# GpSimd gather loop: a scratch buffer, a semaphore and a paced run of memsets between pairs of gathers

A Trainium2 kernel in raw Bass, reviewed for correctness before it was run.

## The reference

~~~python
import numpy as np
import jax
import jax.numpy as jnp
def _softmax(x, axis=-1):
    return jax.nn.softmax(x, axis=axis)
def _gelu(x):
    return jax.nn.gelu(x, approximate=True)
def _silu(x):
    return jax.nn.silu(x)
def _sigmoid(x):
    return jax.nn.sigmoid(x)
def _layernorm(x, axis=-1, eps=1e-05):
    m = jnp.mean(x, axis=axis, keepdims=True)
    v = jnp.var(x, axis=axis, keepdims=True)
    return (x - m) / jnp.sqrt(v + eps)
def _scatter_add(tgt, idx, src, axis=0):
    return tgt.at[idx].add(src)
def _segment_sum(src, seg, n):
    return jax.ops.segment_sum(src, seg, n)
kernel_name = 'mk_metaformer_d1_conv_nchw128_r2_2fcd9e'
def setup_inputs(seed: int=0):
    np.random.seed(seed)
    _w = jnp.asarray
    def _rec_inputs():
        import jax
        import jax.numpy as jnp
        _gk = jax.random.key(seed)
        x = -0.0005207 + 1.001 * jax.random.normal(jax.random.fold_in(_gk, 1), (4, 64, 32, 32), jnp.float32)
        return x
    x = _rec_inputs()
    def _L0_conv_setup():
        import jax, jax.numpy as jnp
        import numpy as np
        BN_EPS = 1e-05
        def conv2d(x, w, b, s, p):
            out = jax.lax.conv_general_dilated(x, w, (s, s), [(p, p), (p, p)], dimension_numbers=('NCHW', 'OIHW', 'NCHW'))
            return out + b[None, :, None, None]
        def deform_conv2d(x, offset, mask, weight, s, p):
            B, C, H, W = x.shape
            O, _, k, _ = weight.shape
            T = k * k
            Ho, Wo = (offset.shape[2], offset.shape[3])
            off = offset.reshape(B, T, 2, Ho, Wo)
            ii = jnp.repeat(jnp.arange(k), k).astype(x.dtype)
            jj = jnp.tile(jnp.arange(k), k).astype(x.dtype)
            base_y = (jnp.arange(Ho) * s - p).astype(x.dtype)
            base_x = (jnp.arange(Wo) * s - p).astype(x.dtype)
            py = base_y[None, None, :, None] + ii[None, :, None, None] + off[:, :, 0]
            px = base_x[None, None, None, :] + jj[None, :, None, None] + off[:, :, 1]
            y0 = jnp.floor(py)
            x0 = jnp.floor(px)
            ly = py - y0
            lx = px - x0
            y0i = y0.astype(jnp.int32)
            x0i = x0.astype(jnp.int32)
            x_flat = x.reshape(B, C, H * W)
            def gather(yy, xx):
                valid = ((yy >= 0) & (yy < H) & (xx >= 0) & (xx < W)).astype(x.dtype)
                idx = jnp.clip(yy, 0, H - 1) * W + jnp.clip(xx, 0, W - 1)
                idx_f = jnp.broadcast_to(idx.reshape(B, 1, -1), (B, C, T * Ho * Wo))
                g = jnp.take_along_axis(x_flat, idx_f, axis=2).reshape(B, C, T, Ho, Wo)
                return g * valid[:, None]
            val = ((1 - ly) * (1 - lx))[:, None] * gather(y0i, x0i) + ((1 - ly) * lx)[:, None] * gather(y0i, x0i + 1) + (ly * (1 - lx))[:, None] * gather(y0i + 1, x0i) + (ly * lx)[:, None] * gather(y0i + 1, x0i + 1)
            val = val * mask[:, None]
            w_flat = weight.reshape(O, C, T)
            return jnp.einsum('bcthw,oct->bohw', val, w_flat)
        key = jax.random.key(seed)
        ks = jax.random.split(key, 8)
        B, C1, C2, H, W, k = (4, 64, 64, 32, 32, 3)
        fan_in = C1 * k * k
        return {'x': jax.random.normal(ks[0], (B, C1, H, W), jnp.float32), 'offset_w': 0.01 * jax.random.normal(ks[1], (2 * k * k, C1, k, k), jnp.float32), 'offset_b': jnp.zeros((2 * k * k,), jnp.float32), 'mask_w': 0.01 * jax.random.normal(ks[2], (k * k, C1, k, k), jnp.float32), 'mask_b': jnp.zeros((k * k,), jnp.float32), 'weight': jax.random.normal(ks[3], (C2, C1, k, k), jnp.float32) / np.sqrt(fan_in), 'bn_gamma': 0.5 + jax.random.uniform(ks[4], (C2,), jnp.float32), 'bn_beta': 0.1 * jax.random.normal(ks[5], (C2,), jnp.float32), 'bn_mean': 0.1 * jax.random.normal(ks[6], (C2,), jnp.float32), 'bn_var': 0.5 + jax.random.uniform(ks[7], (C2,), jnp.float32)}
    _L0_conv_all = _L0_conv_setup()
    _L0_conv_in = {k: v for k, v in _L0_conv_all.items() if k in ('offset_w', 'offset_b', 'mask_w', 'mask_b', 'weight', 'bn_gamma', 'bn_beta', 'bn_mean', 'bn_var')}
    del _L0_conv_all
    def _L0_ffn_setup():
        import jax, jax.numpy as jnp
        import numpy as np
        PADDED_SL = 4096
        TEMPERATURE = 1.0
        SIGMA_POW = 0.25
        def _stu_conv(phi, u, n):
            b, sl, d = u.shape
            sgn = jnp.where(jnp.arange(sl) % 2 == 0, 1.0, -1.0).astype(u.dtype)
            sgn3 = sgn[None, :, None]
            Vf = jnp.fft.rfft(phi, n=n, axis=0)
            Uf_p = jnp.fft.rfft(u, n=n, axis=1)
            Uf_m = jnp.fft.rfft(u * sgn3, n=n, axis=1)
            U_plus = jnp.fft.irfft(Vf[None, :, :, None] * Uf_p[:, :, None, :], n=n, axis=1)[:, :sl]
            U_minus = jnp.fft.irfft(Vf[None, :, :, None] * Uf_m[:, :, None, :], n=n, axis=1)[:, :sl]
            U_minus = U_minus * sgn[None, :, None, None]
            return (U_plus, U_minus)
        def _compute_spectral(u, sigma, phi, Mpp, Mpm):
            U_plus, U_minus = _stu_conv(phi, u, PADDED_SL)
            s = sigma ** SIGMA_POW
            out = jnp.einsum('btkd,k,kde->bte', U_plus, s, Mpp)
            out = out + jnp.einsum('btkd,k,kde->bte', U_minus, s, Mpm)
            return out
        def _compute_ar_u(Mu, u):
            sl = u.shape[1]
            out = jnp.zeros(u.shape[:2] + (Mu.shape[-1],), dtype=u.dtype)
            for i in range(Mu.shape[0]):
                ui = jnp.pad(u, ((0, 0), (i, 0), (0, 0)))[:, :sl]
                out = out + jnp.einsum('btd,de->bte', ui, Mu[i])
            return out
        def _stu(u, sigma, phi, Mu, Mpp, Mpm):
            return _compute_spectral(u, sigma, phi, Mpp, Mpm) + _compute_ar_u(Mu, u)
        key = jax.random.key(seed)
        ks = jax.random.split(key, 8)
        b, sl, d, K, k_u = (2, 2048, 64, 16, 3)
        x = jax.random.normal(ks[0], (b, sl, d), dtype=jnp.float32)
        sigma = jax.random.uniform(ks[1], (K,), dtype=jnp.float32, minval=0.001, maxval=1.0)
        phi = jax.random.normal(ks[2], (sl, K), dtype=jnp.float32) / np.sqrt(sl)
        M_u = jax.random.normal(ks[3], (4, k_u, d, d), dtype=jnp.float32) * 0.02
        M_phi_plus = jax.random.normal(ks[4], (4, K, d, d), dtype=jnp.float32) * 0.02
        M_phi_minus = jax.random.normal(ks[5], (4, K, d, d), dtype=jnp.float32) * 0.02
        log_weights = jnp.ones((4,), dtype=jnp.float32)
        u01 = jax.random.uniform(ks[6], (4,), dtype=jnp.float32, minval=1e-06, maxval=1.0 - 1e-06)
        gumbel = -jnp.log(-jnp.log(u01))
        return {'x': x, 'sigma': sigma, 'phi': phi, 'M_u': M_u, 'M_phi_plus': M_phi_plus, 'M_phi_minus': M_phi_minus, 'log_weights': log_weights, 'gumbel': gumbel}
    _L0_ffn_all = _L0_ffn_setup()
    _L0_ffn_in = {k: v for k, v in _L0_ffn_all.items() if k in ('sigma', 'phi', 'M_u', 'M_phi_plus', 'M_phi_minus', 'log_weights', 'gumbel')}
    del _L0_ffn_all
    return {'x': x, 'L0_conv_offset_w': _L0_conv_in['offset_w'], 'L0_conv_offset_b': _L0_conv_in['offset_b'], 'L0_conv_mask_w': _L0_conv_in['mask_w'], 'L0_conv_mask_b': _L0_conv_in['mask_b'], 'L0_conv_weight': _L0_conv_in['weight'], 'L0_conv_bn_gamma': _L0_conv_in['bn_gamma'], 'L0_conv_bn_beta': _L0_conv_in['bn_beta'], 'L0_conv_bn_mean': _L0_conv_in['bn_mean'], 'L0_conv_bn_var': _L0_conv_in['bn_var'], 'L0_ffn_sigma': _L0_ffn_in['sigma'], 'L0_ffn_phi': _L0_ffn_in['phi'], 'L0_ffn_M_u': _L0_ffn_in['M_u'], 'L0_ffn_M_phi_plus': _L0_ffn_in['M_phi_plus'], 'L0_ffn_M_phi_minus': _L0_ffn_in['M_phi_minus'], 'L0_ffn_log_weights': _L0_ffn_in['log_weights'], 'L0_ffn_gumbel': _L0_ffn_in['gumbel']}
def reference(x, L0_conv_offset_w, L0_conv_offset_b, L0_conv_mask_w, L0_conv_mask_b, L0_conv_weight, L0_conv_bn_gamma, L0_conv_bn_beta, L0_conv_bn_mean, L0_conv_bn_var, L0_ffn_sigma, L0_ffn_phi, L0_ffn_M_u, L0_ffn_M_phi_plus, L0_ffn_M_phi_minus, L0_ffn_log_weights, L0_ffn_gumbel):
    import jax
    import jax.numpy as jnp
    def _L0_conv_ref(x, offset_w, offset_b, mask_w, mask_b, weight, bn_gamma, bn_beta, bn_mean, bn_var):
        import jax, jax.numpy as jnp
        import numpy as np
        BN_EPS = 1e-05
        def conv2d(x, w, b, s, p):
            out = jax.lax.conv_general_dilated(x, w, (s, s), [(p, p), (p, p)], dimension_numbers=('NCHW', 'OIHW', 'NCHW'))
            return out + b[None, :, None, None]
        def deform_conv2d(x, offset, mask, weight, s, p):
            B, C, H, W = x.shape
            O, _, k, _ = weight.shape
            T = k * k
            Ho, Wo = (offset.shape[2], offset.shape[3])
            off = offset.reshape(B, T, 2, Ho, Wo)
            ii = jnp.repeat(jnp.arange(k), k).astype(x.dtype)
            jj = jnp.tile(jnp.arange(k), k).astype(x.dtype)
            base_y = (jnp.arange(Ho) * s - p).astype(x.dtype)
            base_x = (jnp.arange(Wo) * s - p).astype(x.dtype)
            py = base_y[None, None, :, None] + ii[None, :, None, None] + off[:, :, 0]
            px = base_x[None, None, None, :] + jj[None, :, None, None] + off[:, :, 1]
            y0 = jnp.floor(py)
            x0 = jnp.floor(px)
            ly = py - y0
            lx = px - x0
            y0i = y0.astype(jnp.int32)
            x0i = x0.astype(jnp.int32)
            x_flat = x.reshape(B, C, H * W)
            def gather(yy, xx):
                valid = ((yy >= 0) & (yy < H) & (xx >= 0) & (xx < W)).astype(x.dtype)
                idx = jnp.clip(yy, 0, H - 1) * W + jnp.clip(xx, 0, W - 1)
                idx_f = jnp.broadcast_to(idx.reshape(B, 1, -1), (B, C, T * Ho * Wo))
                g = jnp.take_along_axis(x_flat, idx_f, axis=2).reshape(B, C, T, Ho, Wo)
                return g * valid[:, None]
            val = ((1 - ly) * (1 - lx))[:, None] * gather(y0i, x0i) + ((1 - ly) * lx)[:, None] * gather(y0i, x0i + 1) + (ly * (1 - lx))[:, None] * gather(y0i + 1, x0i) + (ly * lx)[:, None] * gather(y0i + 1, x0i + 1)
            val = val * mask[:, None]
            w_flat = weight.reshape(O, C, T)
            return jnp.einsum('bcthw,oct->bohw', val, w_flat)
        s, p = (1, 1)
        offset = conv2d(x, offset_w, offset_b, s, p)
        mask = jax.nn.sigmoid(conv2d(x, mask_w, mask_b, s, p))
        out = deform_conv2d(x, offset, mask, weight, s, p)
        scale = bn_gamma / jnp.sqrt(bn_var + BN_EPS)
        out = (out - bn_mean[None, :, None, None]) * scale[None, :, None, None] + bn_beta[None, :, None, None]
        return out * jax.nn.sigmoid(out)
    def _L0_ffn_ref(x, sigma, phi, M_u, M_phi_plus, M_phi_minus, log_weights, gumbel):
        import jax, jax.numpy as jnp
        import numpy as np
        PADDED_SL = 4096
        TEMPERATURE = 1.0
        SIGMA_POW = 0.25
        def _stu_conv(phi, u, n):
            b, sl, d = u.shape
            sgn = jnp.where(jnp.arange(sl) % 2 == 0, 1.0, -1.0).astype(u.dtype)
            sgn3 = sgn[None, :, None]
            Vf = jnp.fft.rfft(phi, n=n, axis=0)
            Uf_p = jnp.fft.rfft(u, n=n, axis=1)
            Uf_m = jnp.fft.rfft(u * sgn3, n=n, axis=1)
            U_plus = jnp.fft.irfft(Vf[None, :, :, None] * Uf_p[:, :, None, :], n=n, axis=1)[:, :sl]
            U_minus = jnp.fft.irfft(Vf[None, :, :, None] * Uf_m[:, :, None, :], n=n, axis=1)[:, :sl]
            U_minus = U_minus * sgn[None, :, None, None]
            return (U_plus, U_minus)
        def _compute_spectral(u, sigma, phi, Mpp, Mpm):
            U_plus, U_minus = _stu_conv(phi, u, PADDED_SL)
            s = sigma ** SIGMA_POW
            out = jnp.einsum('btkd,k,kde->bte', U_plus, s, Mpp)
            out = out + jnp.einsum('btkd,k,kde->bte', U_minus, s, Mpm)
            return out
        def _compute_ar_u(Mu, u):
            sl = u.shape[1]
            out = jnp.zeros(u.shape[:2] + (Mu.shape[-1],), dtype=u.dtype)
            for i in range(Mu.shape[0]):
                ui = jnp.pad(u, ((0, 0), (i, 0), (0, 0)))[:, :sl]
                out = out + jnp.einsum('btd,de->bte', ui, Mu[i])
            return out
        def _stu(u, sigma, phi, Mu, Mpp, Mpm):
            return _compute_spectral(u, sigma, phi, Mpp, Mpm) + _compute_ar_u(Mu, u)
        T = x.shape[1]
        outs = []
        for i, frac in enumerate((1, 2, 4, 8)):
            xi = x[:, :T // frac]
            si = _stu(xi, sigma, phi, M_u[i], M_phi_plus[i], M_phi_minus[i])
            si = jnp.pad(si, ((0, 0), (0, T - si.shape[1]), (0, 0)))
            outs.append(si)
        y_soft = jax.nn.softmax((log_weights + gumbel) / TEMPERATURE)
        y_hard = jax.nn.one_hot(jnp.argmax(y_soft), 4, dtype=y_soft.dtype)
        weights = y_hard - jax.lax.stop_gradient(y_soft) + y_soft
        stacked = jnp.stack(outs, axis=-1)
        return jnp.sum(stacked * weights, axis=-1)
    def _gn(v, G=32, eps=1e-05):
        B_, C_, H_, W_ = v.shape
        g = v.reshape(B_, G, C_ // G, H_, W_)
        m = jnp.mean(g, axis=(2, 3, 4), keepdims=True)
        s = jnp.var(g, axis=(2, 3, 4), keepdims=True)
        return ((g - m) / jnp.sqrt(s + eps)).reshape(v.shape)
    def _ln_c(v, eps=1e-06):
        m = jnp.mean(v, axis=1, keepdims=True)
        s = jnp.var(v, axis=1, keepdims=True)
        return (v - m) / jnp.sqrt(s + eps)
    def _ln_t(v, eps=1e-05):
        m = jnp.mean(v, axis=-1, keepdims=True)
        s = jnp.var(v, axis=-1, keepdims=True)
        return (v - m) / jnp.sqrt(s + eps)
    def _to_tokens(v):
        B_, C_, H_, W_ = v.shape
        return v.reshape(B_, C_, H_ * W_).transpose(0, 2, 1)
    def _from_tokens(t, like):
        B_, C_, H_, W_ = like.shape
        return t.transpose(0, 2, 1).reshape(B_, C_, H_, W_)
    x = x + _L0_conv_ref(_ln_c(x), L0_conv_offset_w, L0_conv_offset_b, L0_conv_mask_w, L0_conv_mask_b, L0_conv_weight, L0_conv_bn_gamma, L0_conv_bn_beta, L0_conv_bn_mean, L0_conv_bn_var)
    t = _to_tokens(x)
    t = t + _L0_ffn_ref(_ln_t(t), L0_ffn_sigma, L0_ffn_phi, L0_ffn_M_u, L0_ffn_M_phi_plus, L0_ffn_M_phi_minus, L0_ffn_log_weights, L0_ffn_gumbel)
    x = _from_tokens(t, x)
    return x
_drawn_inputs = setup_inputs
def setup_inputs(seed=0):
    import zlib
    import numpy as np
    out = dict(_drawn_inputs(seed))
    spreads = {'L0_conv_offset_b': (0.0, 0.1), 'L0_ffn_log_weights': (1.0, 0.2)}
    factors = {}
    for name, (base, spread) in spreads.items():
        noise = np.random.default_rng([zlib.crc32(name.encode()), seed]).standard_normal(out[name].shape)
        drawn = base * np.exp(spread * noise) if base else spread * noise
        out[name] = jnp.asarray(drawn.astype(out[name].dtype))
    for name, factor in factors.items():
        out[name] = (out[name] * factor).astype(out[name].dtype)
    return out
~~~

## The kernel before

This version passed the check below.

Parts that the change does not touch are left out, as marked.

~~~python
import numpy as np
import concourse.bass as bass
from concourse import mybir
from contextlib import ExitStack
F32, F16, I32 = mybir.dt.float32, mybir.dt.float16, mybir.dt.int32
ALU, ACT, AX = mybir.AluOpType, mybir.ActivationFunctionType, mybir.AxisListType
P = 128
B, C, H, W = 4, 64, 32, 32
T = H * W
BP = B // 2
NJ = T // (2 * P)
NQ = BP * NJ
NR = 2 * NQ
BLK = 4
TAPS = 9
NOFF = 3 * TAPS
NCH = 32
ROW = 4 * C
SIDE = H + 1
IMAGE = SIDE * W + 1
PH, PW = H + 2, W + 2
K = 16
HALF = T // 2
BRANCHES = 4
HLEN = HALF + 2
HPAD = P + 2
HROW = HPAD + HALF + 2
START = 2
LN1_EPS, LN2_EPS, BN_EPS = 1e-6, 1e-5, 1e-5
U_SCALE = 32.0
PHI_SCALE = 256.0
SEGS = [(0, HALF // 8), (HALF // 8, HALF // 4), (HALF // 4, HALF // 2), (HALF // 2, HALF)]
RSQRT_SEED = float(0x5F3759DF)
TAP_HALVES = (range(0, 5), range(5, 9))
WARM_UP = 9
HOSTED_AT = ((3, 4, 5), (11, 12, 13))
ODD_TOKENS_AT, LAGS_AT, TOKENS_AT = 3, 5, 10
def metaformer_kernel(nc, x, offset_w, offset_b, mask_w, mask_b, weight, gamma, beta, mean, var,
                      sigma, phi, m_u, m_plus, m_minus, log_weights, gumbel, ident_in, grid_in, first_row_in, out):
    ctx = ExitStack()
    with ctx:
        def sb(name, shape, dt=F32):
            return ctx.enter_context(nc.sbuf_tensor(name, shape, dt))
        def sem(name):
            return ctx.enter_context(nc.semaphore(name))
        def dram(name, shape, dt=F32):
            return nc.dram_tensor(name, shape, dt, kind="Internal").ap()
        def ap(a, offset, dims):
            return bass.AP(a.tensor, offset, dims)
        table = [dram(f"corner_table{i}", [2 * IMAGE + 1, 2 * C]) for i in range(BP)]
        corners = [t for t in table]
        hankel = dram("filter_rows", [K, 4, HROW], F16)
        ident_swap = sb("ident_swap", [P, 3, P])
        ident, swap = ident_swap[:, 0, :], ident_swap[:, 1, :]
        fold = ident_swap[:, 2, 0:C]
        grid = sb("grid", [P, 8, NOFF])
        first_row = sb("first_row", [P, BLK])
        zeros = sb("zeros", [C, 2 * C])
        ones = sb("ones", [K, P])
        off_bias = sb("off_bias", [P, NOFF])
        w_off = sb("w_off", [P, TAPS, NCH])
        w_scaled = sb("w_scaled", [C, TAPS * C])
        w_main = sb("w_main", [P, 5, C])
        bn_col = sb("bn_col", [C, 2])
        bn_row = sb("bn_row", [P, 4, C])
        x_tok = sb("x_tok", [P, NQ, 2, 2, C])
        stat = sb("stat", [P, 6, 16])
        offs = sb("offs", [P, NQ, BLK, NOFF])
        mask = sb("mask", [P, NQ, BLK, TAPS])
        pos = sb("pos", [P, BLK, TAPS, 2])
        pos_i = sb("pos_i", [P, BLK, TAPS, 2], I32)
        corner = sb("corner", [P, BLK, TAPS, 2])
        frac = sb("frac", [P, BLK, TAPS, 2])
        anti = sb("anti", [P, BLK, TAPS, 2])
        my = sb("my", [P, 2, BLK, TAPS])
        idx_f = sb("idx_f", [P, BLK, TAPS])
        idx = sb("idx", [P, 2, BLK, TAPS], I32)
        G = sb("G", [P, BLK, TAPS, ROW])
        V = sb("V", [P, 2, TAPS * C])
        vT = sb("vT", [P, 2, 5, P])
        y_chan = sb("y_chan", [P, P])
        expo = sb("expo", [P, 2, C])
        sil = sb("sil", [P, 2, C])
        cen = sb("cen", [P, 2, C])
        sq = sb("sq", [P, 2, C])
        st2 = sb("st2", [P, 6, 2])
        u_tok = sb("u_tok", [P, 2 * C])
        u_hi = sb("u_hi", [P, NQ, 2, 2, C], F16)
        u_lo = sb("u_lo", [P, NQ, 2, 2, C], F16)
        f_max = sb("f_max", [K, 4])
        f_diag = sb("f_diag", [K, K])
        sig = sb("sig", [P, 4, K])
        f_scale = sb("f_scale", [P, K])
        br = sb("br", [P, 10, BRANCHES])
        mu_raw = sb("mu_raw", [C, BRANCHES, 3 * C])
        mu = sb("mu", [P, 4, 3, C])
        u_conv = sb("u_conv", [P, 2, 2, 2, 2, P])
        w_diag = u_conv[:].rearrange("s g k b p a -> s (g k b p a)")[:, 0:BRANCHES * 3 * P].rearrange("s (r v d) -> s r v d", r=BRANCHES, v=3)
        o_sb = sb("o_sb", [P, 2, 2 * P])
        mixed = sb("mixed", [P, 2, P])
        filt = sb("filt", [P, K * 2 * HLEN])
        filt_h = filt[:].bitcast(F16).rearrange("s (k p h c) -> s k p h c", k=K, p=2, h=2)
        mixw = sb("mixw", [P, 4, 2, K * C])
        mixw_flat = mixw[:].rearrange("c s p k -> c (s p k)")
        late = 8 * 2 * HLEN
        m_raw = filt[:, late:late + 4096].rearrange("d (r m k e) -> d r m (k e)", r=BRANCHES, m=2, k=8)
        n_pad_flat = filt[:, late + 4096:late + 4096 + BP * PH * PW]
        n_pad = n_pad_flat.rearrange("c (b y x) -> c b y x", b=BP, y=PH)
        off_ch = filt[:, late + 6408:late + 7432].rearrange("n (b s) -> n b s", b=2)
        w_raw = filt[0:C, late + 7432:late + 8008]
        x_ch = mixw_flat[:, 0:BP * T].rearrange("c (b t) -> c b t", b=BP)
        x_rev = mixw_flat[:, BP * T:2 * BP * T].rearrange("c (b t) -> c b t", b=BP)
        w_off_dup = mixw_flat[0:NOFF, 4096:5248].rearrange("o (t h c) -> o t h c", t=TAPS, h=2)
        w_off_raw = mixw_flat[0:NOFF, 5248:5824]
        centred, squared = filt[:, 0:16 * C], filt[:, 16 * C:32 * C]
        f_rows = filt[0:K, 2048:2048 + 2 * HROW].bitcast(F16).rearrange("k (p h c) -> k p h c", p=2, h=2)
        phi_sb = filt[:, 3400:3528].rearrange("s (j p k) -> s j p k", j=NJ, p=2)
        n_uT = sb("n_uT", [P, 2 * BP * (1 + HALF)])
        n_tok = n_uT[:, 0:NQ * 4 * C].rearrange("s (q b p c) -> s q b p c", q=NQ, b=2, p=2)
        uT = n_uT[:].rearrange("c (p b a) -> c p b a", p=2, b=BP)
        bank = [ctx.enter_context(nc.psum_tensor(f"bank{i}", [P, 512], F32)) for i in range(8)]
        conv_ps, acc_ps = bank[0:2], bank[2:4]
        val_ps, tail_ps = bank[4:6], bank[6]
        off_bank = ((bank[7], bank[3]), (bank[2], bank[3]))
        scale_ps = bank[2]
        wts = bank[7][:, 0:2 * BLK * TAPS * 4].rearrange("s (z k t n) -> s z k t n", z=2, k=BLK, t=TAPS)
        tok_ps = [a[:, 256:256 + P] for a in acc_ps]
        y_ps, y_chan_ps = tail_ps[:, 256:256 + 2 * C], tail_ps[:, 384:384 + P]
        s_x = [sem(f"s_x{i}") for i in range(BP)]
        s_ident, s_const, s_woff, s_w, s_bn, s_phi, s_mats, s_small = (
            sem(n) for n in ("s_ident", "s_const", "s_woff", "s_w", "s_bn", "s_phi", "s_mats", "s_small"))
        ones_ready = sem("ones_ready")
        zeroed, border_stored = sem("zeroed"), sem("border_stored")
        table_stored = [[sem(f"table_stored{i}{j}") for j in range(2)] for i in range(BP)]
        x_reversed = sem("x_reversed")
        x_turned, x_copied, n_ready, n_turned, n_copied = (
            sem(n) for n in ("x_turned", "x_copied", "n_ready", "n_turned", "n_copied"))
        woff_ready, woff_turned, woff_copied = sem("woff_ready"), sem("woff_turned"), sem("woff_copied")
        w_ready, w_turned, w_copied = sem("w_ready"), sem("w_turned"), sem("w_copied")
        phi_turned, f_rows_ready, f_rows_stored = sem("phi_turned"), sem("f_rows_ready"), sem("f_rows_stored")
        diag_ready, f_scale_ready, f_scale_done = sem("diag_ready"), sem("f_scale_ready"), sem("f_scale_done")
        w_diag_ready, mats_summed, mu_summed = sem("w_diag_ready"), sem("mats_summed"), sem("mu_summed")
        mats_ready, mu_ready, uT_zeroed = sem("mats_ready"), sem("mu_ready"), sem("uT_zeroed")
        off_done, off_laid, off_turned, off_copied, mask_exp = (
            sem(n) for n in ("off_done", "off_laid", "off_turned", "off_copied", "mask_exp"))
        br_ready, br_exp = sem("br_ready"), sem("br_exp")
        idx_ready = sem("idx_ready")
        gathered = [sem(f"gathered{i}") for i in range(BLK)]
        v_ready = [sem(f"v_ready{i}") for i in range(2)]
        val_copied, y_done, y_exp, y_used, u_ready = (
            sem(n) for n in ("val_copied", "y_done", "y_exp", "y_used", "u_ready"))
        val_turned, y_convolved, y_copied = sem("val_turned"), sem("y_convolved"), sem("y_copied")
        u_turned, u_copied = sem("u_turned"), sem("u_copied")
        filt_loaded = [sem(f"filt_loaded{k}") for k in range(K)]
        conv_done = [sem(f"conv_done{i}") for i in range(2)]
        conv_copied = [sem(f"conv_copied{i}") for i in range(2)]
        pass_mixed, mixed_copied, pass_turned = sem("pass_mixed"), sem("mixed_copied"), sem("pass_turned")
        out_copied, out_stored = sem("out_copied"), [sem(f"out_stored{i}") for i in range(2)]
        dve_step = sem("dve_step")
        pool_marks, pe_marks, dve_marks, act_marks = (sem(f"{n}_marks") for n in ("pool", "pe", "dve", "act"))
        N_SMALL = 3
        N_MATS = 5 * BRANCHES
        block = ctx.enter_context(nc.Block())
        def load_matrices(engine, i, m, branches):
            for r in branches:
                for kh in range(2):
                    engine.dma_start(m_raw[C * kh:C * kh + C, r, i, :].rearrange("d (k e) -> d k e", k=8),
                                     ap(m, (r * K + 8 * kh) * C * C, [[C, C], [C * C, 8], [1, C]])).then_inc(s_mats, 16)
        def store_image(engine, bp, b2, cy):
            engine.wait_ge(n_ready, b2 + 1 if bp == 0 else 3)
            for x1 in range(2):
                first = 1 + b2 * IMAGE + (H - 8 * NJ + 1 - cy) * W + x1
                engine.dma_start(ap(table[bp], first * 2 * C + cy * C, [[4 * C, P], [8 * W * 2 * C, NJ], [1, C]]),
                                 n_tok[:, NJ * bp:NJ * bp + NJ, b2, x1, :]).then_inc(table_stored[bp][b2], 16)
        @block.sync
        def _(sp):
            sp.dma_start(x_ch[:, 0, :], ap(x, 0, [[T, P], [1, T]])).then_inc(s_x[0], 16)
            sp.dma_start(ident_swap[:], ident_in).then_inc(s_ident, 16)
            sp.dma_start(w_off_raw[0:2 * TAPS, :], ap(offset_w, 0, [[C * TAPS, 2 * TAPS], [1, C * TAPS]])).then_inc(s_woff, 16)
            sp.dma_start(w_off_raw[2 * TAPS:NOFF, :], ap(mask_w, 0, [[C * TAPS, TAPS], [1, C * TAPS]])).then_inc(s_woff, 16)
            sp.dma_start(grid[:], grid_in).then_inc(s_const, 16)
            sp.dma_start(first_row[:], first_row_in).then_inc(s_const, 16)
            sp.dma_start(off_bias[:, 0:2 * TAPS], ap(offset_b, 0, [[0, P], [1, 2 * TAPS]])).then_inc(s_const, 16)
            sp.dma_start(off_bias[:, 2 * TAPS:NOFF], ap(mask_b, 0, [[0, P], [1, TAPS]])).then_inc(s_const, 16)
            sp.dma_start(phi_sb, ap(phi, 0, [[2 * K, P], [2 * P * K, NJ], [1, 2 * K]]).rearrange("s j (p k) -> s j p k", p=2)
                         ).then_inc(s_phi, 16)
            sp.dma_start(x_ch[:, 1, :], ap(x, 2 * C * T, [[T, P], [1, T]])).then_inc(s_x[1], 16)
            sp.wait_ge(zeroed, 1)
            for bp in range(BP):
                for first in (2 * C, 2 * C * (1 + H * W) + C):
                    sp.dma_start(ap(table[bp], first, [[IMAGE * 2 * C, 2], [2 * C, W], [1, C]]), zeros[:, 0:C]
                                 ).then_inc(border_stored, 16)
                sp.dma_start(ap(table[bp], 0, [[IMAGE * 2 * C, 3], [1, 2 * C]]), zeros[0:3, :]).then_inc(border_stored, 16)
            load_matrices(sp, 0, m_plus, range(BRANCHES))
            store_image(sp, 0, 0, 0)
            store_image(sp, 0, 1, 0)
            load_matrices(sp, 1, m_minus, range(2, BRANCHES))
            for r in range(BRANCHES):
                sp.dma_start(mu_raw[:, r, :].rearrange("d (i e) -> d i e", i=3),
                             ap(m_u, r * 3 * C * C, [[C, C], [C * C, 3], [1, C]])).then_inc(s_mats, 16)
            for b2 in range(2):
                for cy in range(2):
                    store_image(sp, 1, b2, cy)
            def load_filters(ks):
                for k in ks:
                    sp.dma_start(filt_h[:, k].rearrange("s p h c -> s (p h) c"),
                                 ap(hankel, k * 4 * HROW + HPAD - 2 - (P - 1), [[1, P], [HROW, 4], [1, HLEN]])
                                 ).then_inc(filt_loaded[k], 16)
            sp.wait_ge(f_rows_ready, 1)
            sp.dma_start(ap(hankel, 0, [[4 * HROW, K], [1, 4 * HROW]]), f_rows.rearrange("k p h c -> k (p h c)")
                         ).then_inc(f_rows_stored, 16)
            sp.wait_ge(f_rows_stored, 16)
            load_filters(range(8))
            sp.wait_ge(mats_summed, 4 * BRANCHES)
            sp.wait_ge(off_turned, 2 * BP)
            sp.wait_ge(w_ready, 2)
            load_filters(range(8, K))
        @block.gpsimd
        def _(pool):
            pool.memset(zeros[:], 0.0).then_inc(zeroed, 1)
            pool.memset(n_pad_flat, 0.0)
            pool.memset(w_off[:], 0.0).then_inc(zeroed, 1)
            pool.wait_ge(border_stored, 16 * 3 * BP)
            for bp in range(BP):
                for q in range(4 * bp, 4 * bp + 4):
                    if q:
                        pool.wait_ge(idx_ready, q + 2)
                    for k in range(BLK):
                        pool.wait_ge(v_ready[k % 2], START + 2 * q + k // 2 - 1)
                        if q == 0 and k < 2:
                            pool.wait_ge(idx_ready, k + 1)
                        if q % NJ == 0 and k < 2:
                            pool.wait_ge(table_stored[bp][k], 16 * 4)
                        for tap in range(TAPS):
                            pool.indirect_dma_start(
                                G[:, k, tap, :], None, corners[bp],
                                bass.IndirectOffsetOnAxis(ap=idx[:, q % 2, k, tap:tap + 1], axis=0)
                            ).then_inc(gathered[k], 16)
        @block.vector
        def _(dve):
            steps = [0]
            def link(ins):
                steps[0] += 1
                ins.then_inc(dve_step, 1)
                dve.wait_ge(dve_step, steps[0])
            def rsqrt(y, v, t):
                link(dve.tensor_scalar(t.bitcast(I32), v.bitcast(I32), 1, None, ALU.logical_shift_right))
                link(dve.tensor_scalar(y.bitcast(I32), t.bitcast(I32), -1.0, RSQRT_SEED, ALU.mult, ALU.add))
                for _ in range(3):
                    link(dve.scalar_tensor_tensor(t, y, -0.5, y, ALU.mult, ALU.mult))
                    link(dve.tensor_tensor(t, t, v, ALU.mult))
                    link(dve.scalar_tensor_tensor(y, t, 1.5, y, ALU.add, ALU.mult))
            for s in (*v_ready, y_used):
                dve.sem_inc(s, START)
            dve.memset(ones[:], 1.0).then_inc(ones_ready, 1)
            dve.memset(f_rows, 0.0)
            def reverse_pixels(bp):
                dve.wait_ge(s_x[bp], 16)
                dve.tensor_copy(x_rev[:, bp, :], x_ch[:, bp, ::-1]).then_inc(x_reversed, 1)
            reverse_pixels(0)
            dve.wait_ge(s_woff, 32)
            raw = w_off_raw.rearrange("o (c t) -> o t c", t=TAPS)
            dve.tensor_copy(w_off_dup[:, :, 0, :], raw)
            dve.tensor_copy(w_off_dup[:, :, 1, :], raw).then_inc(woff_ready, 1)
            def normalise_pixels(bp, b2s):
                g = 8 * len(b2s)
                images = slice(b2s[0], b2s[-1] + 1)
                at = slice(8 * b2s[0], 8 * b2s[0] + g)
                qs = slice(NJ * bp, NJ * bp + NJ)
                xs = x_tok[:, qs, :, images].rearrange("s q p b c -> s (q p) b c")
                cent = centred[:, C * 8 * b2s[0]:C * (8 * b2s[0] + g)].rearrange("s (g b c) -> s g b c", g=8, c=C)
                tmp = squared[:, C * 8 * b2s[0]:C * (8 * b2s[0] + g)].rearrange("s (g b c) -> s g b c", g=8, c=C)
                st = [stat[:, i, at].rearrange("s (g b) -> s g b", g=8) for i in range(6)]
                shape = [P, 8, len(b2s), C]
                dve.wait_ge(x_copied, 2 * (bp + 1))
                link(dve.tensor_reduce(st[0], xs, AX.X, ALU.add))
                link(dve.tensor_scalar(st[1], st[0], 1.0 / C, None, ALU.mult))
                link(dve.tensor_tensor(cent, xs, st[1].unsqueeze(3).broadcast_to(shape), ALU.subtract))
                link(dve.tensor_tensor(tmp, cent, cent, ALU.mult))
                link(dve.tensor_reduce(st[2], tmp, AX.X, ALU.add))
                link(dve.tensor_scalar(st[3], st[2], 1.0 / C, LN1_EPS, ALU.mult, ALU.add))
                rsqrt(stat[:, 4, at], stat[:, 3, at], stat[:, 5, at])
                for b2 in b2s:
                    for p in range(2):
                        last = dve.tensor_tensor(n_tok[:, qs, b2, 1 - p, :][:, ::-1],
                                                 cent.rearrange("s (q p) b c -> s q p b c", p=2)[:, :, p, b2 - b2s[0]],
                                                 st[4].rearrange("s (q p) b -> s q p b", p=2)[:, :, p, b2 - b2s[0]].unsqueeze(2).broadcast_to([P, NJ, C]),
                                                 ALU.mult)
                last.then_inc(n_ready, 1)
            def offsets(bp, b2):
                dve.wait_ge(off_turned, 2 * bp + b2 + 1)
                dst = offs[:, 4 * bp:4 * bp + 4, b2::2, :].rearrange("s (g j) p n -> s g (j p) n", g=2)
                src = off_bank[bp][b2][:, 0:256].rearrange("s (m g n) -> s g m n", m=4, g=2)
                dve.tensor_tensor(dst, grid[:].rearrange("s (g m) n -> s g m n", g=2), src[:, :, :, 0:NOFF], ALU.subtract).then_inc(off_copied, 1)
                dve.wait_ge(off_copied, 2 * bp + b2 + 1)
            def masks(bp):
                m = mask[:, 4 * bp:4 * bp + 4].rearrange("s q k t -> s (q k t)")
                dve.wait_ge(mask_exp, bp + 1)
                link(dve.tensor_scalar(m, m, 1.0, None, ALU.add))
                link(dve.reciprocal(m, m))
            def positions(q, ks=slice(0, BLK)):
                o = offs[:, q, ks, 0:2 * TAPS].rearrange("s k (t a) -> s k t a", a=2)
                n = o.shape[1]
                at, at_i, low = pos[:, ks], pos_i[:, ks], corner[:, ks]
                link(dve.tensor_scalar(at, o, 0.0, float(H + 1), ALU.max, ALU.min))
                link(dve.tensor_copy(at_i, at))
                link(dve.tensor_tensor(low, at_i, at, ALU.is_gt))
                link(dve.tensor_tensor(low, at_i, low, ALU.subtract))
                link(dve.tensor_scalar(low, low, float(H), None, ALU.min))
                dve.tensor_tensor(frac[:, ks], at, low, ALU.subtract)
                link(dve.scalar_tensor_tensor(idx_f[:, ks], low[:, :, :, 0], float(W), low[:, :, :, 1], ALU.mult, ALU.add))
                dve.tensor_tensor(idx[:, q % 2, ks], idx_f[:, ks], first_row[:, ks].unsqueeze(2).broadcast_to([P, n, TAPS]), ALU.add
                                  ).then_inc(idx_ready, 1)
            def weights(q):
                slot, mk = q % 2, mask[:, q]
                link(dve.tensor_scalar(anti[:], frac[:], -1.0, 1.0, ALU.mult, ALU.add))
                dve.scalar_tensor_tensor(anti[:, :, :, 1], corner[:, :, :, 1], 0.5, anti[:, :, :, 1], ALU.is_gt, ALU.mult)
                dve.scalar_tensor_tensor(frac[:, :, :, 1], corner[:, :, :, 1], W - 0.5, frac[:, :, :, 1], ALU.is_lt, ALU.mult)
                dve.tensor_tensor(my[:, 0], mk, anti[:, :, :, 0], ALU.mult)
                link(dve.tensor_tensor(my[:, 1], mk, frac[:, :, :, 0], ALU.mult))
                for cy in range(2):
                    dve.tensor_tensor(wts[:, slot, :, :, cy], my[:, cy], anti[:, :, :, 1], ALU.mult)
                    last = dve.tensor_tensor(wts[:, slot, :, :, 2 + cy], my[:, cy], frac[:, :, :, 1], ALU.mult)
                link(last)
            def branch_logits():
                dve.wait_ge(s_small, 16 * N_SMALL)
                link(dve.tensor_tensor(br[:, 2, :], br[:, 0, :], br[:, 1, :], ALU.add))
                link(dve.tensor_reduce(br[:, 3, 0:1], br[:, 2, :], AX.X, ALU.max))
                dve.tensor_scalar(br[:, 4, :], br[:, 2, :], br[:, 3, 0:1], None, ALU.subtract).then_inc(br_ready, 1)
                for r in range(BRANCHES):
                    dve.memset(br[:, 8, r:r + 1], float(BRANCHES - r))
            def branch_weights():
                dve.wait_ge(br_exp, 1)
                link(dve.reciprocal(br[:, 3, 2:3], br[:, 3, 1:2]))
                link(dve.tensor_scalar(br[:, 6, :], br[:, 5, :], br[:, 3, 2:3], None, ALU.mult))
                link(dve.tensor_reduce(br[:, 3, 3:4], br[:, 6, :], AX.X, ALU.max))
                link(dve.scalar_tensor_tensor(br[:, 7, :], br[:, 6, :], br[:, 3, 3:4], br[:, 8, :], ALU.is_ge, ALU.mult))
                link(dve.tensor_reduce(br[:, 3, 0:1], br[:, 7, :], AX.X, ALU.max))
                link(dve.tensor_scalar(br[:, 7, :], br[:, 7, :], br[:, 3, 0:1], None, ALU.is_equal))
                link(dve.tensor_tensor(br[:, 7, :], br[:, 7, :], br[:, 6, :], ALU.subtract))
                link(dve.tensor_tensor(br[:, 9, :], br[:, 7, :], br[:, 6, :], ALU.add))
                both = ident_swap[:, 2, :].rearrange("c (h d) -> c h d", h=2)
                for r in range(BRANCHES):
                    for v in range(3):
                        dst = w_diag[:, r, v, :].rearrange("c (h d) -> c h d", h=2)
                        if v == 0:
                            last = dve.tensor_scalar(dst, both, br[:, 9, r:r + 1], None, ALU.mult)
                            continue
                        for h in range(2):
                            sign = 1.0 if h == v - 1 else -1.0
                            last = dve.tensor_scalar(dst[:, h], both[:, h], br[:, 9, r:r + 1], sign, ALU.mult, ALU.mult)
                last.then_inc(w_diag_ready, 1)
            def spectrum_scales():
                rsqrt(sig[:, 1, :], sig[:, 0, :], sig[:, 2, :])
                link(dve.tensor_tensor(sig[:, 1, :], sig[:, 1, :], sig[:, 0, :], ALU.mult))
                rsqrt(sig[:, 3, :], sig[:, 1, :], sig[:, 2, :])
                link(dve.tensor_tensor(sig[:, 3, :], sig[:, 3, :], sig[:, 1, :], ALU.mult))
            def main_weights():
                dve.wait_ge(s_bn, 16 * 6)
                bn = bn_row[C:C + 1]
                tmp = expo[C:C + 1]
                link(dve.tensor_scalar(bn[:, 3, :], bn[:, 3, :], BN_EPS, None, ALU.add))
                rsqrt(tmp[:, 0, :], bn[:, 3, :], tmp[:, 1, :])
                link(dve.tensor_tensor(bn[:, 0, :], bn[:, 0, :], tmp[:, 0, :], ALU.mult))
                link(dve.tensor_tensor(bn[:, 2, :], bn[:, 2, :], bn[:, 0, :], ALU.mult))
                dve.tensor_tensor(w_main[C:C + 1, 4, :], bn[:, 1, :], bn[:, 2, :], ALU.subtract).then_inc(w_ready, 1)
                dve.wait_ge(s_w, 16)
                link(dve.tensor_scalar(bn_col[:, 1:2], bn_col[:, 1:2], BN_EPS, None, ALU.add))
                rsqrt(st2[0:C, 0, 0:1], bn_col[:, 1:2], st2[0:C, 1, 0:1])
                link(dve.tensor_tensor(bn_col[:, 0:1], bn_col[:, 0:1], st2[0:C, 0, 0:1], ALU.mult))
                dve.tensor_scalar(w_scaled[:].rearrange("o (t c) -> o t c", t=TAPS),
                                  w_raw.rearrange("o (c t) -> o t c", t=TAPS), bn_col[:, 0:1], None, ALU.mult
                                  ).then_inc(w_ready, 1)
            def filter_rows():
                dve.wait_ge(phi_turned, 1)
                for par in range(2):
                    last = dve.tensor_reduce(f_max[:, 2 + par:3 + par], val_ps[par][0:K, :], AX.X, ALU.max, apply_absolute_value=True)
                link(last)
                link(dve.tensor_tensor(f_max[:, 0:1], f_max[:, 2:3], f_max[:, 3:4], ALU.max))
                link(dve.tensor_scalar(f_max[:, 0:1], f_max[:, 0:1], 1e-30, 1.0 / PHI_SCALE, ALU.max, ALU.mult))
                link(dve.reciprocal(f_max[:, 1:2], f_max[:, 0:1]))
                for par in range(2):
                    row = f_rows[:, par, :, HPAD:HPAD + HALF]
                    link(dve.tensor_scalar(row[:, 0, :], val_ps[par][0:K, :], f_max[:, 1:2], None, ALU.mult))
                    last = dve.scalar_tensor_tensor(row[:, 1, :], val_ps[par][0:K, :], f_max[:, 1:2], row[:, 0, :], ALU.mult, ALU.subtract)
                last.then_inc(f_rows_ready, 1)
                link(dve.reciprocal(f_max[:, 2:3], f_max[:, 1:2]))
                dve.tensor_scalar(f_diag[:], ident[0:K, 0:K], f_max[:, 2:3], None, ALU.mult).then_inc(diag_ready, 1)
            def weigh(q, p, b2):
                k = 2 * p + b2
                dve.wait_ge(gathered[k], 16 * TAPS * (q + 1))
                g = G[:, k].rearrange("s t (n c) -> s (t n) c", c=C)
                w = wts[:, q % 2, k].rearrange("s t n -> s (t n)").unsqueeze(2).broadcast_to([P, 4 * TAPS, C])
                link(dve.tensor_tensor(g, g, w, ALU.mult))
                link(dve.tensor_tensor(G[:, k, :, 0:2 * C], G[:, k, :, 0:2 * C], G[:, k, :, 2 * C:4 * C], ALU.add))
                if b2 == 0:
                    dve.wait_ge(val_turned, START + 2 * q + p)
                dve.tensor_tensor(V[:, b2].rearrange("s (t c) -> s t c", c=C), G[:, k, :, 0:C], G[:, k, :, C:2 * C], ALU.add
                                  ).then_inc(v_ready[b2], 1)
            def activate(q, p):
                r = 2 * q + p
                x2 = x_tok[:, q, p]
                dve.wait_ge(y_exp, r + 1)
                link(dve.tensor_scalar(expo[:], expo[:], 1.0, None, ALU.add))
                link(dve.reciprocal(sil[:], expo[:]))
                dve.tensor_tensor(sil[:], y_ps.rearrange("s (b c) -> s b c", b=2), sil[:], ALU.mult).then_inc(y_used, 1)
                dve.wait_ge(y_used, START + r + 1)
                link(dve.tensor_tensor(x2, x2, sil[:], ALU.add))
            def normalise(q, p):
                r = 2 * q + p
                x2 = x_tok[:, q, p]
                hi, lo = u_hi[:, q, :, p], u_lo[:, q, :, p]
                u = u_tok[:].rearrange("s (b c) -> s b c", b=2)
                link(dve.tensor_reduce(st2[:, 0, :], x2, AX.X, ALU.add))
                link(dve.tensor_scalar(st2[:, 1, :], st2[:, 0, :], 1.0 / C, None, ALU.mult))
                link(dve.tensor_tensor(cen[:], x2, st2[:, 1, :].unsqueeze(2).broadcast_to([P, 2, C]), ALU.subtract))
                link(dve.tensor_tensor(sq[:], cen[:], cen[:], ALU.mult))
                link(dve.tensor_reduce(st2[:, 2, :], sq[:], AX.X, ALU.add))
                link(dve.tensor_scalar(st2[:, 3, :], st2[:, 2, :], 1.0 / C, LN2_EPS, ALU.mult, ALU.add))
                rsqrt(st2[:, 4, :], st2[:, 3, :], st2[:, 5, :])
                dve.wait_ge(u_turned, START + r)
                link(dve.tensor_tensor(u, cen[:],
                                       st2[:, 4, :].unsqueeze(2).broadcast_to([P, 2, C]), ALU.mult))
                link(dve.tensor_scalar(hi, u, U_SCALE, None, ALU.mult))
                dve.scalar_tensor_tensor(lo, u, U_SCALE, hi, ALU.mult, ALU.subtract).then_inc(u_ready, 1)
            def finish(q, p):
                activate(q, p)
                normalise(q, p)
            normalise_pixels(0, (0,))
            normalise_pixels(0, (1,))
            reverse_pixels(1)
            dve.wait_ge(s_const, 64)
            link(dve.tensor_tensor(grid[:], grid[:], off_bias[:].unsqueeze(1).broadcast_to([P, 8, NOFF]), ALU.subtract))
            branch_logits()
            offsets(0, 0)
            positions(0, slice(0, BLK, 2))
            branch_weights()
            offsets(0, 1)
            positions(0, slice(1, BLK, 2))
# ... lines 440 to 842 left out
_INS = ['x', 'L0_conv_offset_w', 'L0_conv_offset_b', 'L0_conv_mask_w', 'L0_conv_mask_b', 'L0_conv_weight',
        'L0_conv_bn_gamma', 'L0_conv_bn_beta', 'L0_conv_bn_mean', 'L0_conv_bn_var', 'L0_ffn_sigma', 'L0_ffn_phi',
        'L0_ffn_M_u', 'L0_ffn_M_phi_plus', 'L0_ffn_M_phi_minus', 'L0_ffn_log_weights', 'L0_ffn_gumbel']
def constants():
# ... lines 847 to 854 left out
    return {"ident": np.stack([np.eye(P), np.eye(P)[::-1], np.tile(np.eye(C), (2, 2))], 1).astype(np.float32), "grid": grid, "first_row": np.tile(first, (P, 1))}
def kernel(**inputs):
# ... lines 857 to 862 left out
    for name, a in [(n, inputs[n]) for n in _INS] + list(constants().items()):
        a = _np.ascontiguousarray(a)
        arrays[f"in_{name}_dram"] = a
        args.append(nc.dram_tensor(f"in_{name}_dram", a.shape, _mybir.dt.from_np(a.dtype), kind="ExternalInput").ap())
    args.append(nc.dram_tensor("out_0_dram", (B, C, H, W), _mybir.dt.float32, kind="ExternalOutput").ap())
# ... lines 868 to 871 left out
~~~

## The change

The change paces the GpSimd queue that issues the corner gathers. After each pair of blocks (`k` = 1 and `k` = 3) the engine clears a private 4 KiB-per-partition scratch tile seven times, waiting for each clear to finish. This spaces out the bursts of 18 indirect DMAs, so descriptor generation and the gathers do not run without a break beside the Vector engine's work. The data path is meant to stay as it was.

~~~diff
--- before.py
+++ after.py
@@ -32,8 +32,9 @@
 SEGS = [(0, HALF // 8), (HALF // 8, HALF // 4), (HALF // 4, HALF // 2), (HALF // 2, HALF)]
 RSQRT_SEED = float(0x5F3759DF)
 TAP_HALVES = (range(0, 5), range(5, 9))
 WARM_UP = 9
+REST, RESTS = 1024, 7
 HOSTED_AT = ((3, 4, 5), (11, 12, 13))
 ODD_TOKENS_AT, LAGS_AT, TOKENS_AT = 3, 5, 10
 def metaformer_kernel(nc, x, offset_w, offset_b, mask_w, mask_b, weight, gamma, beta, mean, var,
                       sigma, phi, m_u, m_plus, m_minus, log_weights, gumbel, ident_in, grid_in, first_row_in, out):
@@ -86,8 +87,9 @@
         st2 = sb("st2", [P, 6, 2])
         u_tok = sb("u_tok", [P, 2 * C])
         u_hi = sb("u_hi", [P, NQ, 2, 2, C], F16)
         u_lo = sb("u_lo", [P, NQ, 2, 2, C], F16)
+        rest = sb("rest", [P, REST])
         f_max = sb("f_max", [K, 4])
         f_diag = sb("f_diag", [K, K])
         sig = sb("sig", [P, 4, K])
         f_scale = sb("f_scale", [P, K])
@@ -143,9 +145,9 @@
         mats_ready, mu_ready, uT_zeroed = sem("mats_ready"), sem("mu_ready"), sem("uT_zeroed")
         off_done, off_laid, off_turned, off_copied, mask_exp = (
             sem(n) for n in ("off_done", "off_laid", "off_turned", "off_copied", "mask_exp"))
         br_ready, br_exp = sem("br_ready"), sem("br_exp")
-        idx_ready = sem("idx_ready")
+        idx_ready, rested = sem("idx_ready"), sem("rested")
         gathered = [sem(f"gathered{i}") for i in range(BLK)]
         v_ready = [sem(f"v_ready{i}") for i in range(2)]
         val_copied, y_done, y_exp, y_used, u_ready = (
             sem(n) for n in ("val_copied", "y_done", "y_exp", "y_used", "u_ready"))
@@ -235,8 +237,12 @@
                             pool.indirect_dma_start(
                                 G[:, k, tap, :], None, corners[bp],
                                 bass.IndirectOffsetOnAxis(ap=idx[:, q % 2, k, tap:tap + 1], axis=0)
                             ).then_inc(gathered[k], 16)
+                        if k % 2:
+                            for i in range(RESTS):
+                                pool.memset(rest[:], 0.0).then_inc(rested, 1)
+                                pool.wait_ge(rested, RESTS * (2 * q + k // 2) + i + 1)
         @block.vector
         def _(dve):
             steps = [0]
             def link(ins):
~~~

## The check

The check is the build for the chip, then a run in the instruction-level simulator with its race detector on. The run must end, and the outputs must be finite and agree with the reference within bounds. The ways it can end:

A. it passes
B. a data race: two accesses to the same memory (SBUF, PSUM or DRAM) that nothing orders, a PSUM bank conflict among them
C. a semaphore race: a wait that different increments can meet, or an increment or clear that is not ordered with a wait and can change what the wait sees
D. deadlock or hang: instructions wait on each other for ever, whether the build finds the cycle, the simulator stops, or the run times out
E. NaN or inf turns up in an output or on the way
F. wrong values: finite, but they differ from the reference by more than the check allows
G. a read of memory that was never written or still holds another tile's data, or an access out of bounds
H. the build refuses the kernel: no space, an operand or instruction that the hardware rules do not allow, or a check of the builder such as low-precision accumulation
I. the chip stops the program with an error

## The review, before the run

**SBUF space.** This is the place that deserves the least trust, because `rest` adds 1024 × 4 = 4096 bytes per partition to a kernel that is already large.

The biggest tensors, in bytes per partition, are:
- `filt` 16·2·514·4 = 65792
- `G` 36864
- `mixw` 32768
- `n_uT` 8208
- `x_tok` 8192 and `u_conv` 8192
- `vT` 5120 and `V` 4608
- `u_hi` and `u_lo`, 4096 each

Adding every `sb(...)` in the listing gives about 207300 before and 211396 after. The Trainium skill's SBUF page puts the usable space on trn2 at about 208 KiB, which is 212992, once the DMA-descriptor scratch is taken off. That leaves roughly 1.4 KB.

Rounding each tensor up to 32 bytes costs about 150 bytes, and rounding to 64 costs under 600. It still fits. All visible allocations stand ahead of the engine blocks, so the omitted lines are unlikely to add any. The margin is thin but positive.

**Semaphore `rested`, counts.** `q` runs 0..7 over both values of `bp`, since `range(4 * bp, 4 * bp + 4)` does not restart. `k % 2` selects `k` = 1 and 3, so `2 * q + k // 2` takes 0, 1, 2, …, 15 in order.

Each of those 16 visits makes `RESTS` = 7 increments. Before clear `i` of visit n the count is 7n + i, and the wait asks for `RESTS * n + i + 1`. That is exactly the value after this clear. The last wait asks for 7·15 + 7 = 112, and 112 increments are made. No wait is short and none is met early.

**Semaphore `rested`, owners.** Only GpSimd memsets increment it and only GpSimd waits on it. At most one increment is outstanding at a time, so no other increment can meet a wait. The kernel now declares about 96 semaphores against the 256 on the core, of which some are reserved.

**Write after write on `rest`.** The Trainium skill's GPSIMD page says consecutive Pool instructions are no barrier between the cores. Here each clear carries `.then_inc(rested, 1)` and the next follows `pool.wait_ge(rested, …)`. The first clear of a visit follows the last wait of the visit before. Nothing else reads or writes `rest`, so there is no uninitialised read either.

**Deadlock.** The added waits depend only on the memset just issued on the same engine. They need nothing from Vector, TensorE, ScalarE or a DMA. Gathers already issued for `k` = 0, 1 still complete and still raise `gathered[k]` by 16 each, so `dve.wait_ge(gathered[k], 16 * TAPS * (q + 1))` is still met. The later waits on `v_ready`, `idx_ready` and `table_stored` keep their order and thresholds. Delaying the queue cannot close a cycle.

**Buffers in flight.** `G[:, k]` is still guarded by `pool.wait_ge(v_ready[k % 2], START + 2 * q + k // 2 - 1)`. The `idx` slots still rely on the same `idx_ready` and `gathered` waits. The change removes no edge and only adds program delay, so an ordering that held through semaphores still holds. PSUM is untouched by GpSimd. The only remaining worry is an ordering that held by timing alone, and no visible line suggests one.

**Hardware rules.** The operand is fp32 SBUF with 128 partitions and unit step, the same form as the existing `pool.memset(w_off[:], 0.0)`. The insertion moves later tensors by 4096 bytes, so their alignment is unchanged.

**Run length.** There are 112 clears of 1024 elements. At about one element per cycle and 1.2 GHz each takes about 0.9 µs, or roughly 100 µs in total. That slows the kernel but is finite.

**Values and NaN.** No data tensor, index or weight changes. The output arithmetic is that of the version before.

Chances: A 94%, B 1%, C 1%, D 1%, E 0.3%, F 0.5%, G 0.2%, H 1.8%, I 0.2%.

Forecast: A

## The result

The version passed the check. It also gave the right result on a Trainium2 chip.

## An earlier try

An earlier version of this change failed with a data race:

~~~text
RaceCondition: Single-core race (core 0)
WRITE(rest) without proper synchronization with prior op WRITE(rest) which is Pool instruction #26, but this WRITE is only synchronized with Pool instructions through #7.
Prior Instruction I-191 :  PL Memset out=[dt.float32@rest_set:[[1024, 128], [1, 1024]]] mode=Const constant=0 
Current Instruction I-192 :  PL Memset out=[dt.float32@rest_set:[[1024, 128], [1, 1024]]] mode=Const constant=0 
~~~

From that version to this one:

~~~diff
--- before.py
+++ after.py
@@ -27,19 +27,19 @@
 HROW = HPAD + HALF + 2
 START = 2
 LN1_EPS, LN2_EPS, BN_EPS = 1e-6, 1e-5, 1e-5
 U_SCALE = 32.0
 PHI_SCALE = 256.0
 SEGS = [(0, HALF // 8), (HALF // 8, HALF // 4), (HALF // 4, HALF // 2), (HALF // 2, HALF)]
 RSQRT_SEED = float(0x5F3759DF)
 TAP_HALVES = (range(0, 5), range(5, 9))
 WARM_UP = 9
-REST = 1024
+REST, RESTS = 1024, 7
 HOSTED_AT = ((3, 4, 5), (11, 12, 13))
 ODD_TOKENS_AT, LAGS_AT, TOKENS_AT = 3, 5, 10
 def metaformer_kernel(nc, x, offset_w, offset_b, mask_w, mask_b, weight, gamma, beta, mean, var,
                       sigma, phi, m_u, m_plus, m_minus, log_weights, gumbel, ident_in, grid_in, first_row_in, out):
     ctx = ExitStack()
     with ctx:
         def sb(name, shape, dt=F32):
             return ctx.enter_context(nc.sbuf_tensor(name, shape, dt))
         def sem(name):
@@ -140,19 +140,19 @@
         woff_ready, woff_turned, woff_copied = sem("woff_ready"), sem("woff_turned"), sem("woff_copied")
         w_ready, w_turned, w_copied = sem("w_ready"), sem("w_turned"), sem("w_copied")
         phi_turned, f_rows_ready, f_rows_stored = sem("phi_turned"), sem("f_rows_ready"), sem("f_rows_stored")
         diag_ready, f_scale_ready, f_scale_done = sem("diag_ready"), sem("f_scale_ready"), sem("f_scale_done")
         w_diag_ready, mats_summed, mu_summed = sem("w_diag_ready"), sem("mats_summed"), sem("mu_summed")
         mats_ready, mu_ready, uT_zeroed = sem("mats_ready"), sem("mu_ready"), sem("uT_zeroed")
         off_done, off_laid, off_turned, off_copied, mask_exp = (
             sem(n) for n in ("off_done", "off_laid", "off_turned", "off_copied", "mask_exp"))
         br_ready, br_exp = sem("br_ready"), sem("br_exp")
-        idx_ready = sem("idx_ready")
+        idx_ready, rested = sem("idx_ready"), sem("rested")
         gathered = [sem(f"gathered{i}") for i in range(BLK)]
         v_ready = [sem(f"v_ready{i}") for i in range(2)]
         val_copied, y_done, y_exp, y_used, u_ready = (
             sem(n) for n in ("val_copied", "y_done", "y_exp", "y_used", "u_ready"))
         val_turned, y_convolved, y_copied = sem("val_turned"), sem("y_convolved"), sem("y_copied")
         u_turned, u_copied = sem("u_turned"), sem("u_copied")
         filt_loaded = [sem(f"filt_loaded{k}") for k in range(K)]
         conv_done = [sem(f"conv_done{i}") for i in range(2)]
         conv_copied = [sem(f"conv_copied{i}") for i in range(2)]
@@ -233,20 +233,21 @@
                             pool.wait_ge(idx_ready, k + 1)
                         if q % NJ == 0 and k < 2:
                             pool.wait_ge(table_stored[bp][k], 16 * 4)
                         for tap in range(TAPS):
                             pool.indirect_dma_start(
                                 G[:, k, tap, :], None, corners[bp],
                                 bass.IndirectOffsetOnAxis(ap=idx[:, q % 2, k, tap:tap + 1], axis=0)
                             ).then_inc(gathered[k], 16)
                         if k % 2:
-                            for _ in range(8):
-                                pool.memset(rest[:], 0.0)
+                            for i in range(RESTS):
+                                pool.memset(rest[:], 0.0).then_inc(rested, 1)
+                                pool.wait_ge(rested, RESTS * (2 * q + k // 2) + i + 1)
         @block.vector
         def _(dve):
             steps = [0]
             def link(ins):
                 steps[0] += 1
                 ins.then_inc(dve_step, 1)
                 dve.wait_ge(dve_step, steps[0])
             def rsqrt(y, v, t):
                 link(dve.tensor_scalar(t.bitcast(I32), v.bitcast(I32), 1, None, ALU.logical_shift_right))
~~~

## Which parts matter

Each of these was run through the same check:

- the change without its part at lines 239 to 239 (from `@block.vector`) of the kernel before: passed the check

## Why

The only part of the change that issues instructions in the printed code is the clear-and-wait loop after blocks `k` = 1 and `k` = 3. With that loop left out, and `rest` and `rested` still declared, the version passed. The earlier try had a loop at the same place without waits, and it failed. So the loop is where the result is decided, and the semaphore is what makes it hold.

**Write after write on `rest`.** Every clear writes the same 4 KiB per partition. The earlier loop was `for _ in range(8):` around a bare `pool.memset(rest[:], 0.0)`. The detector reported `WRITE(rest) without proper synchronization with prior op WRITE(rest)`, with both writes on Pool. Program order on Pool therefore does not count as an order here.

Now each clear carries `.then_inc(rested, 1)`, and `pool.wait_ge(rested, RESTS * (2 * q + k // 2) + i + 1)` stands before the next one. The last wait of one visit also orders the first clear of the following visit, 18 gathers later.

**The count.** `q` runs 0 to 7 across both values of `bp`, so `2 * q + k // 2` takes 0 to 15, once each and in order. Clear `i` of visit n raises the count from 7n + i to 7n + i + 1, and the wait asks for exactly that. The last wait asks for 112, and 112 increments are made.

Three small slips would break this; none of them was run.
- Without the `+ 1`, the wait is already met by earlier clears, and the race on `rest` should return.
- With only `i + 1` as the target, visits after the first find a count of at least 7, so their waits order nothing.
- With 8 as the multiplier and 7 clears, the first wait of visit 1 asks for 9 when the count can only reach 8. Only Pool raises `rested`, and Pool is the one waiting, so it would stop for ever.

Using `RESTS` both as the loop bound and as the multiplier rules out the last slip.

**Single owner.** Only the memsets raise `rested` and only Pool waits on it. One increment is outstanding at a time, so no other increment can meet a wait.

**The gathers.** The loop comes after the nine `indirect_dma_start` calls of the block and touches neither `G` nor `idx`. The guards `pool.wait_ge(v_ready[k % 2], ...)`, `idx_ready` and `table_stored` keep their thresholds. A wait that depends only on the clear just issued on the same engine cannot close a cycle with Vector.

**Space.** The listed `sb` tensors come to 207300 bytes per partition before and 211396 after. The review's limit is about 208 KiB, so about 1.4 KB remains. The passing build settles that it fits. A scratch tile of 8 KiB per partition would exceed that limit (not run).

**Not settled.** No time is shown, so nothing above says whether the pauses help. The earlier try stopped on its race, so no output of it is shown. Nothing reads `rest` and every write puts 0.0 there, so wrong values from that race are not evident. The move from 8 clears to 7 came together with the semaphore and was not run alone, but the message names missing synchronisation and not the number of clears.

## On a chip

The chip run gave the right result, so what stays open is timing: no run time is shown, and so neither the length of the pauses nor their effect on the gathers. The Trainium skill's SBUF page says GpSimd and a Vector instruction in a two-port mode lock each other out of a shared port pair, so a clear on a chip may wait for Vector or hold it up; that rests on the page, and no measurement of this kernel is shown.

## The review in hindsight

The forecast was right, and the step that decided it was the pair of findings on `rested`: "That is exactly the value after this clear", and that each clear's increment and wait stand before the next clear. The earlier try confirms the second: the clears without those two calls were refused as a race on `rest`. The SBUF sum was also done in full and agrees with the listing.

One argument is looser than it looks. For write after write, the review leans on the rule that consecutive Pool instructions are no barrier between the cores. The hazard which the page draws from that rule is an instruction that reads partitions which a different core wrote. Here every clear covers the same 128 partitions, so each core rewrites its own 16. What requires the wait in this check is the detector's refusal of two Pool writes of the same bytes with neither a covering wait nor an explicit drain between them. The conclusion is the same, but a reader who knew only the cross-core rule might have excused the earlier version.

## What to carry to other kernels

When filler or pacing instructions are added to a hand-synchronised queue, treat their scratch buffer like any other: the earlier try was refused for repeated writes of one unread tile by one engine. On GpSimd, give each write an increment and wait for that exact count before the next, or put an explicit drain between them. Check the wait's formula over every trip of all enclosing loops, with the number of increments per visit and the multiplier taken from one constant. Add the scratch tile to the SBUF total before trusting that it fits.
